# A change to a kernel

A Trainium2 kernel in raw Bass. Each change is traced through the code before it is run; then its result is given, and at the end why.

## The inputs

From the reference program:

~~~python
kernel_name = 'mk_adaln_ffn_d2_seqx_r4_4a1fcb'
~~~

The reference program's inputs, by name, type and shape:

~~~text
x: float32 [16, 256, 256]
itok_B_0_2: int32 [16]
itok_B_0_30: int32 [16]
L0_cond_W1: float32 [256, 64]
L0_cond_b1: float32 [64]
L0_cond_v: float32 [64]
L0_ffn_wg: float32 [32, 256]
L0_ffn_w1: float32 [32, 256, 256]
L0_ffn_w2: float32 [32, 256, 256]
L0_ffn_w3: float32 [32, 256, 256]
L0_ffn_sw1: float32 [256, 256]
L0_ffn_sw2: float32 [256, 256]
L0_ffn_sw3: float32 [256, 256]
L1_cond_W: float32 [32, 256, 256]
L1_cond_b: float32 [32, 256]
L1_ffn_ln1_g: float32 [256]
L1_ffn_ln1_b: float32 [256]
L1_ffn_Wqkv: float32 [256, 768]
L1_ffn_Wproj: float32 [256, 256]
L1_ffn_ln2_g: float32 [256]
L1_ffn_ln2_b: float32 [256]
L1_ffn_Wgate: float32 [256, 8]
L1_ffn_W1: float32 [8, 256, 1024]
L1_ffn_b1: float32 [8, 1024]
L1_ffn_W2: float32 [8, 1024, 256]
L1_ffn_b2: float32 [8, 256]
~~~

## The kernel

This version passes the check below. Parts that the changes do not touch are left out, as marked.

~~~python
from contextlib import ExitStack
import numpy as np
import concourse.bass as bass
from concourse import mybir
F32 = mybir.dt.float32
BF16 = mybir.dt.bfloat16
F32R = mybir.dt.float32r
I32 = mybir.dt.int32
U32 = mybir.dt.uint32
ALU = mybir.AluOpType
ACT = mybir.ActivationFunctionType
AX = mybir.AxisListType
P = 128
B, T, D = 16, 256, 256
N = B * T
NT = N // P
TB = T // P
DC = D // P
A0 = 64
E0, K0, G0, KG0 = 32, 4, 8, 4
CAP0 = int(1.25 * N * K0 / E0)
S0 = E0 * CAP0
# ... lines 23 to 26 left out
H, HD = 16, 16
HP = 32
HG = P // HP
NG = H // HG
EPS = 1e-5
NEG = -1e30
class Mark:
    def __init__(self, sem, value):
        self.sem, self.value = sem, value
class Queue:
    def __init__(self, new_sem, name):
        self.new_sem, self.name = new_sem, name
        self.steps, self.seen, self.last = [], {}, None
    def stage(self, what):
        self.sem, self.count = self.new_sem(f"{self.name}_{what}"), 0
    def wait(self, *marks):
        for m in marks:
            if m is not None and self.seen.get(id(m.sem), 0) < m.value:
                self.seen[id(m.sem)] = m.value
                self.steps.append(lambda e, m=m: e.wait_ge(m.sem, m.value))
    def run(self, fn, *marks):
        self.wait(*marks)
        self.steps.append(fn)
    def mark(self, fn, *marks):
        self.wait(*marks)
        self.count += 1
        self.last = Mark(self.sem, self.count)
        self.steps.append(lambda e, s=self.sem: fn(e).then_inc(s, 1))
        return self.last
    def chain(self, fn, *marks):
        return self.mark(fn, self.last, *marks)
    def play(self, engine):
        for step in self.steps:
            step(engine)
class Lane:
    def __init__(self, sem):
        self.sem, self.count = sem, 0
    def dma(self, queue, fn, *marks):
        queue.wait(*marks)
        self.count += 16
        queue.steps.append(lambda e: fn(e).then_inc(self.sem, 16))
        return Mark(self.sem, self.count)
def wide(ap, axis, shape):
    return ap.unsqueeze(axis).broadcast_to(shape)
def shape_constants():
    p = np.arange(P)
    ident = np.eye(P, dtype=np.float32)
    before = (p[:, None] < p[None, :]).astype(np.float32)
# ... lines 75 to 87 left out
    small = np.concatenate([
        np.tile(np.arange(G0), (P, 1)), np.tile(np.arange(E0), (P, 1)),
        np.tile(np.arange(E0) * CAP0 - S0, (P, 1)), np.tile(np.arange(E1) * CAP1 - S1, (P, 1)),
# ... lines 91 to 98 left out
def bass_adaln_ffn(nc, io, out, debug=None):
    ctx = ExitStack()
    with ctx:
        return _build(nc, ctx, io, out, debug)
def _build(nc, ctx, io, out, debug):
    def sem(name):
        return ctx.enter_context(nc.semaphore(name))
    def lanes(name, n):
        return [Lane(sem(f"{name}{i}")) for i in range(n)]
    def sb(name, shape, dt=F32, scope=ctx):
        return scope.enter_context(nc.sbuf_tensor(name, shape, dt))
    pe, act, dve, pool, sp = (Queue(sem, n) for n in ("pe", "act", "dve", "pool", "sp"))
    engines = [pe, act, dve, pool]
    def stage(name):
        for q in engines:
            q.stage(name)
    def meet(*queues):
        ends = [q.last for q in queues]
        for q in queues:
            q.wait(*ends)
    stage("pool0")
    PS = ctx.enter_context(nc.psum_tensor("banks", [P, 8, 512], F32))
    pooled = nc.dram_tensor("pooled", (N, D), F32, kind="Internal").ap()
    table0 = nc.dram_tensor("table0", (S0, 1), U32, kind="Internal").ap()
    done0 = nc.dram_tensor("done0", (S0 + 1, D), F32, kind="Internal").ap()
    normed = nc.dram_tensor("normed", (N + 1, D), F32, kind="Internal").ap()
    table1 = nc.dram_tensor("table1", (S1, 2), F32, kind="Internal").ap()
    X = sb("X", [P, NT, D])
    BIG = sb("BIG", [P, DC * N])
    XFT = BIG[:, :].rearrange("p (c n) -> p c n", c=DC)
    ident = sb("ident", [P, P])
    before = sb("before", [P, P])
# ... lines 131 to 154 left out
    def load_x(q, w):
        x_ready[q] = x_in[q].dma(sp, lambda e: e.dma_start(
            X[:, q * 8:q * 8 + w, :], x_v[:, q * 8:q * 8 + w, :]))
# ... lines 158 to 186 left out
    NXF = 4
    xf_out = lanes("xf_out", NXF)
    XF = sb("XF", [P, NXF, TB, D], scope=s)
# ... lines 190 to 224 left out
    M = {}
    def transposes(bank, src, waits):
        for c in range(DC):
            for t in range(TB):
                fn = lambda e, c=c, t=t: e.transpose(PS[:, bank, c * T + t * P:c * T + (t + 1) * P],
                                                     src(t)[:, c * P:(c + 1) * P], ident[:, :])
                if c == DC - 1 and t == TB - 1:
                    return pe.mark(fn, *waits)
                pe.run(fn, *waits)
    def bank2(bank, n=T):
        return PS[:, bank, :].rearrange("p (a n) -> p a n", n=n)
    def p_transpose(b):
        m = transposes(0, lambda t: X[:, TB * b + t, :], [c_base, x_ready[b // 4], M.get(("xT", b - 1))])
        M["xT", b] = act.mark(lambda e: e.activation(xT[:, b % 2, :, :], bank2(0), ACT.Copy), m, M.get(("hid", b - 2)))
    def p_hidden(b):
        for c in range(DC):
            fn = lambda e, c=c: e.matmul(PS[0:A0, 1, 0:T], w1c[:, c, :], xT[:, b % 2, c, :], start=(c == 0), stop=(c == DC - 1))
            if c < DC - 1:
                pe.run(fn, M["xT", b], M.get(("aT", b - 1)), c_cond)
        M["hid", b] = m = pe.mark(fn)
        M["aT", b] = act.mark(lambda e: e.activation(aT[:, b % 2, :], PS[0:A0, 1, 0:T], ACT.Tanh, bias=b1c[:, 0:1]),
                              m, c_cond, M.get(("sc", b - 2)))
    def p_mask(b):
        i = b % 2
        dve.mark(lambda e: e.scalar_tensor_tensor(mask[:, i, :, :], poolc[:, 1, :, :], kind[:, 0, b:b + 1],
                                                  poolc[:, 0, :, :], ALU.mult, ALU.add), M.get(("msc", b - 2)))
        M["mask", b] = dve.chain(lambda e: e.scalar_tensor_tensor(mask[:, i, :, :], poolc[:, 2, :, :], kind[:, 1, b:b + 1],
                                                                  mask[:, i, :, :], ALU.mult, ALU.add))
    def p_scores(b):
        i = b % 2
        M["sc", b] = m = pe.mark(lambda e: e.matmul(PS[:, 2, 0:T], vb[:, :], aT[:, i, :], start=True, stop=True),
                                 M["aT", b], m_vb, M.get(("msc", b - 1)))
        M["msc", b] = dve.mark(lambda e: e.tensor_tensor(msc[:, i, :, :], mask[:, i, :, :], wide(PS[:, 2, 0:T], 1, [P, TB, T]),
                                                         ALU.add), m, M["mask", b], M.get(("exp", b - 2)))
        m = dve.chain(lambda e: e.tensor_reduce(nmax[:, i, :], msc[:, i, :, :], AX.X, ALU.max, negate=True))
        for c in range(TB):
            m2 = act.mark(lambda e, c=c: e.activation(pr[:, i, c, :], msc[:, i, c, :], ACT.Exp, bias=nmax[:, i, c:c + 1],
                                                      accum_out=psum_[:, i, c:c + 1]), m, M.get(("prT_pe", b - 2)),
                          M.get(("pinv", b - 2)))
        M["exp", b] = m2
    def p_turn(b):
        i = b % 2
        m = None
        for lc in range(TB):
            for jc in range(TB):
                fn = lambda e, lc=lc, jc=jc: e.transpose(PS[:, 3, lc * T + jc * P:lc * T + (jc + 1) * P],
                                                         pr[:, i, jc, lc * P:(lc + 1) * P], ident[:, :])
                if lc == TB - 1 and jc == TB - 1:
                    m = pe.mark(fn)
                else:
                    pe.run(fn, M["exp", b], M.get(("prT", b - 1)))
        M["prT_pe", b] = m
# ... lines 277 to 279 left out
    def p_mix(b):
        i = b % 2
        for jc in range(TB):
            for lc in range(TB):
                fn = lambda e, jc=jc, lc=lc: e.matmul(PS[:, 4, jc * D:(jc + 1) * D], prT[:, i, lc, jc * P:(jc + 1) * P],
                                                      X[:, TB * b + lc, :], start=(lc == 0), stop=(lc == TB - 1))
                if jc == TB - 1 and lc == TB - 1:
                    M["mix", b] = m = pe.mark(fn)
                else:
                    pe.run(fn, M["prT", b], M.get(("XF", b - 1)))
        M["XF", b] = dve.mark(lambda e: e.tensor_tensor(XF[:, b % NXF, :, :], bank2(4), wide(pinv[:, i, :], 2, [P, TB, D]),
# ... lines 291 to 293 left out
    def p_turn_back(b):
        m = transposes(5, lambda t: XF[:, b % NXF, t, :], [M["XF", b], M.get(("XFT", b - 1))])
        M["XFT_pe", b] = m
        M["XFT", b] = act.mark(lambda e: e.activation(XFT[:, :, b * T:(b + 1) * T], bank2(5), ACT.Copy), m)
    R = 4
    class Router:
# ... lines 300 to 315 left out
        def choose(self, g, logits, m_logits):
            E, K, t0 = self.E, self.K, g * R
            S3 = [P, R, E]
            dve.chain(lambda e: e.tensor_reduce(self.nm[:, :], logits, AX.X, ALU.max, negate=True), m_logits)
            m = dve.chain(lambda e: e.tensor_tensor(self.sh[:, :, :], logits, wide(self.nm[:, :], 2, S3), ALU.add))
            m = act.mark(lambda e: e.activation(self.ex[:, :, :], self.sh[:, :, :], ACT.Exp), m)
            M["choose_free" + self.tag] = dve.last
            dve.wait(m)
            cand = self.ex
            if self.groups:
                G = self.groups
                dve.mark(lambda e: e.tensor_reduce(self.gs[:, :, :], self.ex[:, :, :].rearrange("p r (g k) -> p r g k", g=G),
                                                   AX.X, ALU.max))
                for r in range(R):
                    dve.chain(lambda e, r=r: e.max(self.gv[:, r, :], self.gs[:, r, :]))
                for r in range(R):
                    dve.chain(lambda e, r=r: e.max_index(self.gi[:, r, :], self.gv[:, r, :], self.gs[:, r, :]))
                dve.chain(lambda e: e.tensor_copy(self.gf[:, :, :], self.gi[:, :, :]))
                dve.chain(lambda e: e.tensor_tensor(self.ghit[:, :, :, :], wide(wide(iota[:, 0:G], 1, [P, R, G]), 2, [P, R, KG0, G]),
                                                    wide(self.gf[:, :, 0:KG0], 3, [P, R, KG0, G]), ALU.is_equal))
                dve.chain(lambda e: e.tensor_reduce(self.gk[:, :, :], self.ghit[:, :, :, :].rearrange("p r k g -> p r g k"),
                                                    AX.X, ALU.add))
                dve.chain(lambda e: e.tensor_scalar(self.gm[:, :, :], self.gk[:, :, :], -1.0, None, ALU.add))
                v4 = lambda a: a[:, :, :].rearrange("p r (g k) -> p r g k", g=G)
                SG = [P, R, G, E // G]
                dve.chain(lambda e: e.tensor_tensor(v4(self.cand), v4(self.ex), wide(self.gk[:, :, :], 3, SG), ALU.mult))
                dve.chain(lambda e: e.tensor_tensor(v4(self.cand), v4(self.cand), wide(self.gm[:, :, :], 3, SG), ALU.add))
                cand = self.cand
            for r in range(R):
                dve.chain(lambda e, r=r: e.max(self.tv[:, r, :], cand[:, r, :]))
            for r in range(R):
                dve.chain(lambda e, r=r: e.max_index(self.ti[:, r, :], self.tv[:, r, :], cand[:, r, :]))
            dve.chain(lambda e: e.tensor_copy(self.tf[:, :, :], self.ti[:, :, :]))
            S4 = [P, R, K, E]
            dve.chain(lambda e: e.tensor_tensor(self.hit[:, :, :, :], wide(wide(iota[:, 0:E], 1, S3), 2, S4),
                                                wide(self.tf[:, :, 0:K], 3, S4), ALU.is_equal))
            m_sel = dve.chain(lambda e: e.tensor_reduce(self.sel[:, :, :], self.hit[:, :, :, :].rearrange("p r k e -> p r e k"),
                                                        AX.X, ALU.add), M.get(("rank" + self.tag, g - 1)))
            m_cum = dve.chain(lambda e: e.tensor_copy(self.cum[:, 0, :], self.cum[:, R, :]))
            for r in range(R):
                m_cum = dve.chain(lambda e, r=r: e.tensor_tensor(self.cum[:, r + 1, :], self.cum[:, r, :], self.sel[:, r, :], ALU.add))
            M["sel" + self.tag, g] = m_cum
            dve.mark(lambda e: e.tensor_reduce(self.den[:, :], self.ex[:, :, :], AX.X, ALU.add))
            if self.groups:
                dve.mark(lambda e: e.tensor_reduce(self.top[:, :], self.tv[:, :, 0:K], AX.X, ALU.add))
                dve.chain(lambda e: e.scalar_tensor_tensor(self.den[:, :], self.den[:, :], 1e-9, self.top[:, :], ALU.mult, ALU.add))
            dve.chain(lambda e: e.reciprocal(self.den[:, :], self.den[:, :]))
            M["w" + self.tag, g] = dve.chain(lambda e: e.tensor_tensor(
                self.weights[:, t0:t0 + R, :], self.tv[:, :, 0:K], wide(self.den[:, :], 2, [P, R, K]), ALU.mult))
# ... lines 365 to 384 left out
    GB = R // TB
    scat0 = Lane(sem("scat0"))
    def p_logits(b):
        for t in range(TB):
            r = (TB * b + t) % R
            for c in range(DC):
# ... lines 391 to 393 left out
                if t == TB - 1 and c == DC - 1:
                    M["lg", b] = pe.mark(fn)
                else:
                    pe.run(fn, M["XFT", b], M.get("choose_free0"))
        if b % GB == GB - 1:
            router0.choose(b // GB, PS[:, 6, 0:R * E0].rearrange("p (r e) -> p r e", r=R), M["lg", b])
    def p_dispatch(b):
        if b % GB != GB - 1:
            return
        g = b // GB
        router0.rank(g, 7)
        for bb in range(b - GB + 1, b + 1):
            for t in range(TB):
                for k in range(K0):
                    M["scat0"] = scat0.dma(pool, lambda e, bb=bb, t=t, k=k: e.indirect_dma_start(
                        table0, bass.IndirectOffsetOnAxis(ap=slot0[:, TB * bb + t, k:k + 1], axis=0),
                        token[:, TB * bb + t:TB * bb + t + 1].bitcast(U32), None, bounds_check=S0 - 1, oob_is_err=False),
                        M["slot0", g], filled0, c_base)
# ... lines 412 to 429 left out
    NXE = 3
    CH = 512
    NCH = N // CH
# ... lines 433 to 442 left out
    def split(hi, lo, x, hi_marks, lo_marks=()):
        m_hi = act.mark(lambda e: e.activation(hi, x, ACT.Copy), *hi_marks)
        m_lo = dve.mark(lambda e: e.tensor_tensor(lo, x, hi.bitcast(F32), ALU.subtract), m_hi, *lo_marks)
        return m_hi, m_lo
    def product(o, a, b, start, stop, marked, *waits):
        for k, (i, j) in enumerate(((0, 0), (0, 1), (1, 0))):
            fn = lambda e, k=k, i=i, j=j: e.matmul(o, a[i], b[j], start=start and k == 0, stop=stop and k == 2,
                                                   skip_group_check=True)
            if marked and k == 2:
                return pe.mark(fn)
            pe.run(fn, *waits)
    parts = [(0, k) for k in range(NCH)] + [(n + 1, 0) for n in range(E0)]
    NPT = len(parts)
    W0, U, Dn = {}, {}, {}
    def load_w0(j):
        names = ("L0_ffn_sw1", "L0_ffn_sw3", "L0_ffn_sw2") if j == 0 else ("L0_ffn_w1", "L0_ffn_w3", "L0_ffn_w2")
        for i, name in enumerate(names):
            src = io[name] if j == 0 else io[name][j - 1]
            W0[j] = w_in[j % NW0].dma(sp, lambda e, i=i, src=src: e.dma_start(
                w0[:, j % NW0, i, :].rearrange("p (c f) -> p c f", c=DC), src.rearrange("(c p) f -> p c f", p=P)),
                *[M.get(("w_split", j - NW0, q)) for q in range(3)])
    def split_w(j, i):
        if j > E0:
            return
        flat = lambda t: t[:, j % 2, i, :, :].rearrange("p c f -> p (c f)")
        free = Dn.get(j - 2) if i == 2 else U.get(j - 2)
        _, M["w_split", j, i] = split(flat(hi_w), flat(lo_w), w0[:, j % NW0, i, :], [W0[j], free])
    for j in range(NW0):
# ... lines 471 to 473 left out
    XE, O = {}, {}
    def load_xe(n):
        for i in range(NS0):
            XE[n] = xe_in[n % NXE].dma(pool, lambda e, i=i: e.indirect_dma_start(
                xe[:, n % NXE, i, :], None, pooled, bass.IndirectOffsetOnAxis(ap=idx0[:, n, i:i + 1], axis=0)),
                m_idx0, *all_stored, M.get(("turned", n - NXE)))
    TURN, OUT = 4, 6
    t_free, o_free, free_h, hidden_free = [None] * 2, [None] * 2, [None] * 2, [None] * 2
    def tokens_x(k):
        i = k % 2
        for c in range(DC):
            _, M["x", k, c] = split(
                hi_x[:, i, c * CH:(c + 1) * CH], lo_x[:, i, c * CH:(c + 1) * CH], XFT[:, c, k * CH:(k + 1) * CH],
                [M.get(("up", k - 2))])
# ... lines 488 to 506 left out
    def up_unit(pt, hc, q, w):
        j, i = parts[pt][0], unit[0] % 2
        unit[0] += 1
        width = CH if j == 0 else CAP0
        for k in range(2):
            for c in range(DC):
# ... lines 513 to 522 left out
        def finish():
            dst = (slice(None), pt % 2, hc, slice(q * w, (q + 1) * w))
            _, M["h", pt, hc, q] = split(hi_h[dst], lo_h[dst], hidden[:, i, 0:w],
                                                            [m2, M.get(("down", pt - 2))])
            hidden_free[i] = M["h", pt, hc, q]
        flush()
        waiting.append(finish)
        M["up", pt] = U[j] = m
    def flush():
        while waiting:
            waiting.pop(0)()
    def down_pair(pt, u):
        j = parts[pt][0]
        n_tiles = (CH if j == 0 else CAP0) // P
        tiles = range(2 * u, min(2 * u + 2, n_tiles))
        if not tiles:
# ... lines 539 to 547 left out
        if j == 0:
            tt = parts[pt][1] * n_tiles + 2 * u
            o_free[u % 2] = dve.mark(lambda e: e.tensor_tensor(X[:, tt:tt + 2, :], X[:, tt:tt + 2, :], bank2(bank), ALU.add), m)
        else:
            n = j - 1
            o_free[u % 2] = M["res", n, u] = dve.mark(lambda e: e.tensor_copy(
                res[:, n % 2, 2 * u:2 * u + w, :], PS[:, bank, 0:w * D].rearrange("p (a n) -> p a n", n=D)), m, O.get(n - 2))
        M["down", pt] = Dn[j] = m
    def store_res(n):
        O[n] = res_out[n % 2].dma(sp, lambda e: e.dma_start(
            done0[n * CAP0:(n + 1) * CAP0, :].rearrange("(p s) d -> p s d", p=P), res[:, n % 2, :, :]),
            *[M["res", n, u] for u in range(3)])
    for i in range(3):
        split_w(0, i)
    load_w0(NW0)
    tokens_x(0)
    for n in range(2):
        load_xe(n)
    for pt in range(NPT + 1):
        if pt < NPT:
            j, k = parts[pt]
            if j:
                for h in range(4):
                    up_unit(pt, h // 2, h % 2, CAP0 // 2)
                    if h < 2:
                        split_w(j + 1, h)
                if j + 1 < E0:
                    load_xe(j + 1)
            else:
                for h in range(2):
                    up_unit(pt, h, 0, CH)
                    if k == NCH - 1:
                        split_w(1, h)
        flush_now = pt >= NPT - 1
        if flush_now:
            flush()
        nxt = pt + 1
        turning = nxt < NPT and parts[nxt][0] > 0
        if turning:
            turn_xe(parts[nxt][0] - 1, range(2))
        elif nxt < NPT:
            tokens_x(nxt)
        if pt > 0:
            down_pair(pt - 1, 0)
        if turning:
            turn_xe(parts[nxt][0] - 1, range(2, 3))
        if pt > 0:
            down_pair(pt - 1, 1)
            down_pair(pt - 1, 2)
            if parts[pt - 1][0]:
                store_res(parts[pt - 1][0] - 1)
        if pt < NPT and (j or k == NCH - 1):
            split_w(j + 1, 2)
            if j + 1 + NW0 <= E0:
                load_w0(j + 1 + NW0)
    all_done0 = [O[E0 - 2], O[E0 - 1]]
    layer0.close()
    stage("attn")
    meet(pe, act, dve, pool)
    region = ExitStack()
    ctx.enter_context(region)
    s = region
    ends = (pe.last, act.last, dve.last, pool.last)
    for q in (sp, pool, act, dve):
        q.wait(*ends, *all_done0)
    NGA = 2
    G0b = sb("G0b", [P, NGA, TB, K0, D], scope=s)
    WS = sb("WS", [P, 2, DC, D], scope=s)
    BS = sb("BS", [P, 2, D], scope=s)
    wqkv = sb("wqkv", [P, DC, 3 * D], scope=s)
    wproj = sb("wproj", [P, DC, D], scope=s)
    wgate = sb("wgate", [P, DC, E1], scope=s)
    lng = sb("lng", [P, 4, DC], scope=s)
    ropec = sb("ropec", [P, TB, 2, 2, HD // 2], scope=s)
    causal_f = sb("causal_f", [P, P], scope=s)
    causal = sb("causal", [P, HG, P], BF16, scope=s)
    ident_b = sb("ident_b", [P, P], BF16, scope=s)
    x1T = sb("x1T", [P, DC, T], scope=s)
    XC = sb("XC", [P, 3, TB, D], scope=s)
    st = sb("st", [P, 2, TB, 6], scope=s)
    mv = sb("mv", [P, 2, TB, 2], scope=s)
    ve = sb("ve", [P, 2, TB], scope=s)
    rs = sb("rs", [P, 2, TB], scope=s)
    xn = sb("xn", [P, TB, D], scope=s)
    hT1 = sb("hT1", [P, DC, T], scope=s)
    NP_ = 4
    QK = sb("QK", [P, TB, 2, H, NP_, HD], F32R, s)
    VP = sb("VP", [P, 2, TB, H, HP], scope=s)
    rm = sb("rm", [P, 2, 2, 2, H, HD], scope=s)
    HQ = P // (NP_ * HD)
    qT = sb("qT", [P, NG, HG // HQ, T], F32R, s)
    kT = sb("kT", [P, NG, HG // HQ, T], F32R, s)
    NPN = 2
    smax = sb("smax", [P, NPN, 2 * HG], scope=s)
    PN = sb("PN", [P, NPN, 3, 512], scope=s)
    PT = sb("PT", [P, NPN, 3, 512], scope=s)
    oT = sb("oT", [P, 2, NG, T], scope=s)
    rsum = sb("rsum", [P, TB, H], scope=s)
    at = sb("at", [P, TB, H, HD], scope=s)
    atT = sb("atT", [P, DC, T], scope=s)
    XR = sb("XR", [P, 2, TB, D], scope=s)
    NXN = 2
    XN2 = sb("XN2", [P, NXN, TB, D], scope=s)
    h2T = atT
    lgs = sb("lgs", [P, R * E1], scope=s)
    router1 = Router(region, "1", E1, K1, 0, CAP1, base1, w_pick1, slot1)
    gat0 = lanes("gat0_", NGA)
    ws_in = lanes("ws_in", 2)
    scat1 = Lane(sem("scat1"))
    xn_out = lanes("xn_out", NXN)
    base_out = Lane(sem("base_out"))
    attn_in = Lane(sem("attn_in"))
    out_v = out.rearrange("b (c p) d -> p (b c) d", p=P)
    for dst, src in ((causal_f[:, :], io["c_causal"]),
                     (wqkv[:, :, :], io["L1_ffn_WqkvT"].rearrange("(c p) f -> p c f", p=P)),
                     (wproj[:, :, :], io["L1_ffn_Wproj"].rearrange("(c p) f -> p c f", p=P)),
                     (wgate[:, :, :], io["L1_ffn_Wgate"].rearrange("(c p) f -> p c f", p=P)),
                     (lng[:, :, :], io["ln_cols"]), (ropec[:, :, :, :, :], io["c_rope"])):
        c_attn = attn_in.dma(sp, lambda e, d=dst, s_=src: e.dma_start(d, s_))
    W_all = io["L1_cond_W"].rearrange("c i o -> (c i) o")
    w1e_in = lanes("w1e_in", 2)
    W1E = {}
    def load_w1e(n, *marks):
        v = BIG[:, (n % 2) * N:(n % 2 + 1) * N]
        w1e_in[n % 2].dma(sp, lambda e: e.dma_start(v[:, 0:DC * F1].rearrange("p (c f) -> p c f", c=DC),
                                                    io["L1_ffn_W1"][n].rearrange("(c p) f -> p c f", p=P)), *marks)
        W1E[n] = w1e_in[n % 2].dma(sp, lambda e: e.dma_start(v[:, DC * F1:].rearrange("p (c f) -> p c f", f=D),
                                                             io["L1_ffn_W2"][n].rearrange("(c p) f -> p c f", p=P)))
    load_w1e(0)
    load_w1e(1)
    errands = []
    def run_errands(n):
        for _ in range(min(n, len(errands))):
            errands.pop(0)()
    def gather(b):
        def result(t, k):
            M["g0", b] = gat0[b % NGA].dma(pool, lambda e: e.indirect_dma_start(
                G0b[:, b % NGA, t, k, :], None, done0,
                bass.IndirectOffsetOnAxis(ap=slot0[:, TB * b + t, k:k + 1], axis=0)), M.get(("comb", b - NGA)), fill_end)
        def matrix(c):
            ws_in[b % 2].dma(pool, lambda e: e.indirect_dma_start(
                WS[:, b % 2, c, :], None, W_all, bass.IndirectOffsetOnAxis(ap=cat_row[:, b, c:c + 1], axis=0)),
                M.get(("xc_pe", b - 2)))
        def bias():
            M["ws", b] = ws_in[b % 2].dma(pool, lambda e: e.indirect_dma_start(
                BS[:, b % 2, :], None, io["L1_cond_b"], bass.IndirectOffsetOnAxis(ap=cat_id[:, b:b + 1], axis=0)),
                M.get(("xc", b - 2)))
        for t in range(TB):
            for k in range(K0):
                errands.append(lambda t=t, k=k: result(t, k))
        for c in range(DC):
            errands.append(lambda c=c: matrix(c))
        errands.append(bias)
    gather(0)
    run_errands(8)
    m_vp0 = pool.mark(lambda e: e.memset(VP[:, :, :, :, :], 0.0))
    m_vp0 = pool.mark(lambda e: e.memset(VP[:, :, :, :, HD:HD + 1], 1.0), m_vp0)
    run_errands(99)
    gather(1)
    run_errands(99)
    for j in range(HG):
        dve.mark(lambda e, j=j: e.tensor_copy(causal[:, j, :], causal_f[:, :]), c_attn)
    m_causal = dve.mark(lambda e: e.tensor_copy(ident_b[:, :], ident[:, :]))
    TBANK, OBANK, LBANK = 3, 5, 6
    light_free = [None, None]
    lcount = [0]
    def light():
        i = lcount[0] % 2
        lcount[0] += 1
        return i, LBANK + i, light_free[i]
    def combine(b, half=None):
        for t in range(TB) if half is None else (half,):
            tt = TB * b + t
            for k in range(K0):
                M["comb", b] = dve.chain(lambda e, t=t, k=k, tt=tt: e.scalar_tensor_tensor(
                    X[:, tt, :], G0b[:, b % NGA, t, k, :], w_pick0[:, tt, k:k + 1], X[:, tt, :], ALU.mult, ALU.add),
                    M["g0", b])
    def a_turn(b):
        i, bank, free = light()
        m = transposes(bank, lambda t: X[:, TB * b + t, :], [M["comb", b], free])
        light_free[i] = M["x1T", b] = act.mark(lambda e: e.activation(x1T[:, :, :], bank2(bank), ACT.Copy),
                                               m, M.get(("xc_pe", b - 1)))
    def tokens_by(bank, src, w, waits):
        for t in range(TB):
            for c in range(DC):
                fn = lambda e, t=t, c=c: e.matmul(PS[:, bank, t * D:(t + 1) * D], src[:, c, t * P:(t + 1) * P], w(c),
                                                  start=(c == 0), stop=(c == DC - 1))
                if t == TB - 1 and c == DC - 1:
                    return pe.mark(fn)
                pe.run(fn, *waits)
    pending = []
    def run_pending():
        while pending:
            pending.pop(0)()
    def norm(src, j, dst, dst_free, then):
        for t in range(TB):
            dve.mark(lambda e, t=t: e.bn_stats(st[:, j, t, :], src[:, t, :]), dve.last)
        for t in range(TB):
            dve.chain(lambda e, t=t: e.bn_aggr(mv[:, j, t, :], st[:, j, t, :]))
        m = dve.chain(lambda e: e.tensor_scalar(ve[:, j, :], mv[:, j, :, 1], EPS, None, ALU.add))
        m = pool.mark(lambda e: e.tensor_tensor(rs[:, j, :], ve[:, j, :], nhalf[:, :], ALU.pow), m, m_nhalf)
        def scale():
            for t in range(TB):
                m2 = dve.mark(lambda e, t=t: e.tensor_scalar(dst[:, t, :], src[:, t, :], mv[:, j, t, 0:1], rs[:, j, t:t + 1],
                                                             ALU.subtract, ALU.mult), m, *dst_free)
            then(m2)
        pending.append(scale)
    def a_matrix(b):
        i, bank, free = light()
        M["xc_pe", b] = m = tokens_by(bank, x1T, lambda c: WS[:, b % 2, c, :], [M["x1T", b], M["ws", b], free])
        light_free[i] = M["xc", b] = dve.mark(lambda e: e.tensor_tensor(
            XC[:, b % 3, :, :], bank2(bank), wide(BS[:, b % 2, :], 1, [P, TB, D]), ALU.add), m, M.get(("xr", b - 3)))
        norm(XC[:, b % 3, :, :], 0, xn, [M.get(("xn_pe", b - 1))], lambda m: M.update({("xn", b): m}))
    def affine_turn(src, waits, j, dst, dst_free):
        i, bank, free = light()
        m = transposes(bank, src, [*waits, free])
        for c in range(DC):
            light_free[i] = act.mark(lambda e, c=c: e.activation(
                dst[:, c, :], PS[:, bank, c * T:(c + 1) * T], ACT.Identity,
                bias=lng[:, j + 1, c:c + 1], scale=lng[:, j, c:c + 1]), m, dst_free, c_attn)
        return m, light_free[i]
    def a_norm_turn(b):
        M["xn_pe", b], M["hT1", b] = affine_turn(lambda t: xn[:, t, :], [M["xn", b]], 0, hT1, M.get(("v_pe", b - 1)))
    def a_qk(b, t):
        i, bank, free = light()
        for c in range(DC):
            fn = lambda e, c=c: e.matmul(PS[:, bank, :], hT1[:, c, t * P:(t + 1) * P], wqkv[:, c, 0:2 * D],
                                         start=(c == 0), stop=(c == DC - 1))
            if c < DC - 1:
                pe.run(fn, M["hT1", b], free, c_attn)
        m = pe.mark(fn)
        halves = "p q (h a f) -> p q (h a) f"
        src = PS[:, bank, :].rearrange("p (q h f) -> p q h f", q=2, f=HD // 2)
        for cs in range(2):
            m1 = dve.mark(lambda e, cs=cs: e.tensor_tensor(
                rm[:, t, cs, :, :, :].rearrange("p q h (a f) -> p q (h a) f", a=2), src,
                wide(ropec[:, t, cs, :, :], 2, [P, 2, 2 * H, HD // 2]), ALU.mult), m, M.get(("qk_split", b - 1, t)), c_attn)
        light_free[i] = m1
        h8 = HD // 2
        dst = rm[:, t, 0, :, :, :]
        pool.mark(lambda e: e.tensor_tensor(dst[:, :, :, 0:h8], rm[:, t, 0, :, :, 0:h8], rm[:, t, 1, :, :, h8:], ALU.subtract),
                  m1)
        M["qk", b, t] = pool.mark(lambda e: e.tensor_tensor(
            dst[:, :, :, h8:], rm[:, t, 1, :, :, 0:h8], rm[:, t, 0, :, :, h8:], ALU.add))
    def a_split_qk(b, t):
        for q in range(2):
            x = wide(rm[:, t, 0, q, :, :], 2, [P, H, 2, HD])
            hi, lo = ((QK[:, t, q, :, 0::2, :], QK[:, t, q, :, 1::2, :]) if q == 0 else
                      (QK[:, t, q, :, 0:2, :], QK[:, t, q, :, 2:4, :]))
            _, M["qk_split", b, t] = split(hi, lo, x, [M["qk", b, t], M.get(("qk_pe", b - 1))])
    def a_v(b):
        i, bank, free = light()
        M["v_pe", b] = m = tokens_by(bank, hT1, lambda c: wqkv[:, c, 2 * D:3 * D], [M["hT1", b], free])
        light_free[i] = M["vp", b] = act.mark(lambda e: e.activation(
            VP[:, b % 2, :, :, 0:HD], PS[:, bank, :].rearrange("p (t h f) -> p t h f", t=TB, h=H), ACT.Copy), m,
            m_vp0, M.get(("pv", b - 2)))
    def a_turn_heads(b, q, g):
        i, bank, free = light()
        for x in range(HG // HQ):
            for t in range(TB):
                h0 = g * HG + x * HQ
                fn = lambda e, x=x, t=t, h0=h0: e.transpose(
                    PS[:, bank, x * T + t * P:x * T + (t + 1) * P],
                    QK[:, t, q, h0:h0 + HQ, :, :].rearrange("p h s f -> p (h s f)").bitcast(F32), ident[:, :])
                if not (x == HG // HQ - 1 and t == TB - 1):
                    pe.run(fn, M["qk_split", b, 0], M["qk_split", b, 1], free)
        M["qk_pe", b] = m = pe.mark(fn)
        if q == 0:
            light_free[i] = M["qT", b, g] = act.mark(lambda e: e.activation(
                qT[:, g, :, :], bank2(bank), ACT.Copy), m, M.get(("scores", b - 1, g)))
        else:
            light_free[i] = M["kT", b, g] = dve.mark(lambda e: e.tensor_copy(
                kT[:, g, :, :], bank2(bank)), m, M.get(("scores", b - 1, g)))
    s_free = [None] * 3
    def open_masked(b, g, part, o, mask):
        pe.run(lambda e: e.matmul(o, ident_b[:, :], mask, start=True, stop=False, skip_group_check=True),
               s_free[part], m_causal, M["qT", b, g], M["kT", b, g])
    def scores(b, g):
        slot = g % NPN
        rows_ = P // HQ
        head = lambda t_, j, c0, c1: t_[(j % HQ) * rows_:(j % HQ + 1) * rows_, g, j // HQ, c0:c1]
        marks = [None] * 3
        for r in range(HQ):
            open_masked(b, g, r, PS[:, r, :].rearrange("p (x h k) -> p x h k", x=2, h=2)[:, :, 1, :], causal[:, 0:2, :])
            for x in range(2):
                fn = lambda e, x=x, r=r: e.matmul(PS[:, r, x * T:(x + 1) * T], head(qT, r + 2 * x, P, T), head(kT, r + 2 * x, 0, T),
                                                  start=False, stop=True, skip_group_check=True)
                if x == 0:
                    pe.run(fn)
            marks[r] = pe.mark(fn)
            if r == 0:
                open_masked(b, g, 2, PS[:, 2, :].rearrange("p (x k) -> p x k", x=HG), causal[:, :, :])
            pe.wait(marks[2])
            for j in (r, r + 2):
                fn = lambda e, j=j: e.matmul(PS[:, 2, j * P:(j + 1) * P], head(qT, j, 0, P), head(kT, j, 0, P),
                                             start=False, stop=True, skip_group_check=True)
                if j == r:
                    pe.run(fn)
            marks[2] = pe.mark(fn)
        for part in range(3):
            heads_, col = (2, 2 * part) if part < 2 else (HG, HG)
            M["smax", b, g, part] = dve.mark(lambda e, part=part, col=col, heads_=heads_: e.tensor_reduce(
                smax[:, slot, col:col + heads_], PS[:, part, :].rearrange("p (x k) -> p x k", x=heads_), AX.X, ALU.max, negate=True),
                marks[part], M.get(("exp", slot)))
        M["scores", b, g] = pe.last
    def exponentials(b, g, part):
        slot = g % NPN
        heads_, width, col = (2, T, 2 * part) if part < 2 else (HG, P, HG)
        for x in range(heads_):
            s_free[part] = act.mark(lambda e, x=x: e.activation(
                PN[:, slot, part, x * width:(x + 1) * width], PS[:, part, x * width:(x + 1) * width], ACT.Exp,
                bias=smax[:, slot, col + x:col + x + 1]), M["smax", b, g, part], M.get(("turned_p", slot)))
        M["exp", slot] = M["exp", b, g] = s_free[part]
    t_free1 = [None, None]
    tcount = [0]
    def turn_p(b, g, part):
        slot = g % NPN
        i = tcount[0] % 2
        tcount[0] += 1
        bank = TBANK + i
        if part < 2:
            srcs = []
            for x in range(2):
                j = part + 2 * x
                srcs += [PN[:, slot, 2, j * P:(j + 1) * P], PN[:, slot, part, x * T:x * T + P]]
        else:
            srcs = [PN[:, slot, j % 2, (j // 2) * T + P:(j // 2 + 1) * T] for j in range(HG)]
        for k, src in enumerate(srcs):
            fn = lambda e, k=k, src=src: e.transpose(PS[:, bank, k * P:(k + 1) * P], src, ident[:, :])
            if k < HG - 1:
                pe.run(fn, M["exp", b, g], t_free1[i])
        m = pe.mark(fn)
        if part < 2:
            t_free1[i] = act.mark(lambda e: e.activation(PT[:, slot, part, :], PS[:, bank, :], ACT.Copy), m, M.get(("pv", slot)))
        else:
            t_free1[i] = dve.mark(lambda e: e.tensor_copy(PT[:, slot, part, :], PS[:, bank, :]), m, M.get(("pv", slot)))
        M["PT", b, g, part] = t_free1[i]
        M["turned_p", slot] = m
    o_free1 = [None]
    def values(b, g):
        slot = g % NPN
        for j in range(HG):
            hh = g * HG + j
            rows_ = slice(HP * j, HP * (j + 1))
            pe.run(lambda e, hh=hh, j=j, rows_=rows_: e.matmul(
                PS[rows_, OBANK, 0:T], VP[:, b % 2, 0, hh, :], PT[:, slot, j % 2, (j // 2) * T:(j // 2 + 1) * T],
                start=True, stop=False, skip_group_check=True), *[M["PT", b, g, q] for q in range(3)], o_free1[0], M["vp", b])
            fn = lambda e, hh=hh, j=j, rows_=rows_: e.matmul(
                PS[rows_, OBANK, P:T], VP[:, b % 2, 1, hh, :], PT[:, slot, 2, j * P:(j + 1) * P],
                start=False, stop=True, skip_group_check=True)
            if j < HG - 1:
                pe.run(fn)
        M["pv", b] = M["pv", slot] = m = pe.mark(fn)
        o_free1[0] = M["oT", b] = act.mark(lambda e: e.activation(oT[:, b % 2, g, :], PS[:, OBANK, 0:T], ACT.Copy), m, M.get(("o_pe", b - 2)))
    def a_outputs(b, t):
        i, bank, free = light()
        for g in range(NG):
            fn = lambda e, g=g: e.transpose(PS[:, bank, g * P:(g + 1) * P], oT[:, b % 2, g, t * P:(t + 1) * P], ident[:, :])
            if g < NG - 1:
                pe.run(fn, M["oT", b], free)
        M["o_pe", b] = m = pe.mark(fn)
        v = PS[:, bank, :].rearrange("p (h f) -> p h f", h=H)
        dve.mark(lambda e: e.reciprocal(rsum[:, t, :], v[:, :, HD]), m)
        light_free[i] = M["at", b] = dve.chain(lambda e: e.tensor_tensor(
            at[:, t, :, :], v[:, :, 0:HD], wide(rsum[:, t, :], 2, [P, H, HD]), ALU.mult), M.get(("at_pe", b - 1)))
    def a_out_turn(b):
        i, bank, free = light()
        M["at_pe", b] = m = transposes(bank, lambda t: at[:, t, :, :].rearrange("p h f -> p (h f)"), [M["at", b], free])
        light_free[i] = M["atT", b] = act.mark(lambda e: e.activation(atT[:, :, :], bank2(bank), ACT.Copy), m, M.get(("proj", b - 1)), M.get(("lg1", b - 1)))
    def a_proj(b):
        i, bank, free = light()
        M["proj", b] = m = tokens_by(bank, atT, lambda c: wproj[:, c, :], [M["atT", b], free])
        j = b % 2
        light_free[i] = M["xr", b] = dve.mark(lambda e: e.tensor_tensor(XR[:, j, :, :], bank2(bank), XC[:, b % 3, :, :], ALU.add),
                                              m, M.get(("base", b - 2)))
        def store(m2):
            M["xn2", b] = m2
            M["xn_out", b] = xn_out[b % NXN].dma(sp, lambda e: e.dma_start(
                normed[b * T:(b + 1) * T, :].rearrange("(c p) d -> p c d", p=P), XN2[:, b % NXN, :, :]), m2)
        norm(XR[:, j, :, :], 1, XN2[:, b % NXN, :, :], [M.get(("xn_out", b - NXN)), M.get(("xn2_pe", b - NXN))], store)
        M["base", b] = pool.mark(lambda e: e.tensor_tensor(X[:, TB * b:TB * b + TB, :], X[:, TB * b:TB * b + TB, :], XR[:, j, :, :], ALU.add),
                                 M["xr", b])
        M["base_out"] = base_out.dma(sp, lambda e: e.dma_start(out_v[:, TB * b:TB * b + TB, :], X[:, TB * b:TB * b + TB, :]), M["base", b])
    def a_gate_turn(b):
        M["xn2_pe", b], M["h2T", b] = affine_turn(lambda t: XN2[:, b % NXN, t, :], [M["xn2", b]], 2, h2T, M.get(("lg1", b - 1)))
    def a_gate(b):
        i, bank, free = light()
        for t in range(TB):
            for c in range(DC):
                fn = lambda e, t=t, c=c: e.matmul(PS[:, bank, t * E1:(t + 1) * E1], h2T[:, c, t * P:(t + 1) * P], wgate[:, c, :],
                                                  start=(c == 0), stop=(c == DC - 1))
                if not (t == TB - 1 and c == DC - 1):
                    pe.run(fn, M["h2T", b], free)
        M["lg1", b] = pe.mark(fn)
        half = (b % GB) * TB * E1
        light_free[i] = dve.mark(lambda e: e.tensor_copy(lgs[:, half:half + TB * E1], PS[:, bank, 0:TB * E1]), M["lg1", b], dve.last)
        if b % GB == GB - 1:
            router1.choose(b // GB, lgs[:, :].rearrange("p (r e) -> p r e", r=R), dve.last)
    def a_dispatch(b):
        if b % GB != GB - 1:
            return
        g = b // GB
        i, bank, free = light()
        pe.wait(free)
        router1.rank(g, bank)
        light_free[i] = M["slot1", g]
        def entry(tt, k):
            M["scat1"] = scat1.dma(pool, lambda e: e.indirect_dma_start(
                table1, bass.IndirectOffsetOnAxis(ap=slot1[:, tt, k:k + 1], axis=0),
                pair1[:, tt, k, :], None, bounds_check=S1 - 1, oob_is_err=False), M["slot1", g], M["w1", g], m_pair, filled1)
        for tt in range(g * R, (g + 1) * R):
            for k in range(K1):
                errands.append(lambda tt=tt, k=k: entry(tt, k))
    def light_stages(b, g, gap):
        run_pending()
        for f, off in PLAN[g, gap]:
            if 0 <= b + off < B and not (b < 0 and f is gather):
                f(b + off)
        run_errands(2)
    turn = lambda q, g: lambda b: a_turn_heads(b, q, g)
    PLAN = {
        (0, 0): [(a_turn, 1), (turn(0, 1), 0)], (0, 1): [(a_gate, -2)],
        (0, 2): [(a_matrix, 1), (turn(1, 1), 0)], (0, 3): [(a_dispatch, -2)],
        (1, 0): [(a_norm_turn, 1), (turn(0, 2), 0)], (1, 1): [(lambda b: a_qk(b, 0), 1)],
        (1, 2): [(lambda b: a_qk(b, 1), 1), (turn(1, 2), 0)],
        (1, 3): [(lambda b: combine(b, 0) if b > 1 else None, 2), (lambda b: a_outputs(b, 0), -1), (lambda b: a_outputs(b, 1), -1)],
        (2, 0): [(a_out_turn, -1), (turn(0, 3), 0)], (2, 1): [(a_v, 1), (turn(1, 3), 0)],
        (2, 2): [(a_proj, -1), (lambda b: a_split_qk(b, 0), 1)],
        (2, 3): [(lambda b: combine(b, 1) if b > 1 else None, 2), (lambda b: a_split_qk(b, 1), 1)],
        (3, 0): [], (3, 1): [(a_gate_turn, -1)],
        (3, 2): [(turn(0, 0), 1), (gather, 3)], (3, 3): [(turn(1, 0), 1)],
    }
    combine(0)
    combine(1)
    gather(2)
    for g in range(NG):
        for gap in range(4):
            light_stages(-1, g, gap)
    for b in range(B + 2):
        for g in range(NG):
            b1, g1 = (b, g - 1) if g >= 1 else (b - 1, g - 1 + NG)
            b2, g2 = (b, g - 2) if g >= 2 else (b - 1, g - 2 + NG)
            if b < B:
                scores(b, g)
            light_stages(b, g, 0)
            if b < B:
                exponentials(b, g, 0)
            if 0 <= b1 < B:
                turn_p(b1, g1, 0)
                turn_p(b1, g1, 1)
            if b < B:
                exponentials(b, g, 1)
            light_stages(b, g, 1)
            if 0 <= b1 < B:
                turn_p(b1, g1, 2)
            if b < B:
                exponentials(b, g, 2)
            light_stages(b, g, 2)
            if 0 <= b2 < B:
                values(b2, g2)
            light_stages(b, g, 3)
    run_errands(99)
    region.close()
    stage("experts1")
    meet(pe, act, dve, pool)
    region = ExitStack()
    ctx.enter_context(region)
    s = region
    ends = (pe.last, act.last, dve.last, pool.last)
    all_normed = [M["xn_out", b] for b in range(B - NXN, B)]
    for q in (sp, pool, act, dve):
        q.wait(*ends, *all_normed, M["base_out"])
    HS = 512
    NH = CAP1 // HS
    NS1 = HS // P
    FC = F1 // P
    tab = sb("tab", [P, E1, CAP1 // P, 2], scope=s)
    xe1 = X[:, 0:3 * NS1, :].rearrange("p (u i) d -> p u i d", u=3)
    res1 = X[:, 3 * NS1:6 * NS1, :].rearrange("p (u i) d -> p u i d", u=3)
    hi_w1, lo_w1 = (sb(n, [P, 2, 2 * DC * F1], F32R, s) for n in ("hi_w1", "lo_w1"))
    hi_x1, lo_x1 = (sb(n, [P, 2, DC, HS], F32R, s) for n in ("hi_x1", "lo_x1"))
    hi_h1, lo_h1 = (sb(n, [P, FC, HS], F32R, s) for n in ("hi_h1", "lo_h1"))
    x1 = sb("x1", [P, 2, HS], scope=s)
    NHF = 3
    hidden1 = sb("hidden1", [P, NHF, HS], scope=s)
    b1s = sb("b1s", [P, E1, FC], scope=s)
    b2s = sb("b2s", [P, 2, D], scope=s)
    lng1 = sb("lng1", [P, 4, DC], scope=s)
    xe1_in = lanes("xe1_in", 3)
    b2_in = lanes("b2_in", 2)
    res1_out = lanes("res1_out", 3)
    tab_in = Lane(sem("tab_in")).dma(sp, lambda e: e.dma_start(
        tab[:, :, :, :], table1.rearrange("(e p i) w -> p e i w", e=E1, p=P)), M["scat1"])
    e1_in = Lane(sem("e1_in"))
    e1_in.dma(sp, lambda e: e.dma_start(b1s[:, :, :], io["b1_cols"]))
    c_e1 = e1_in.dma(sp, lambda e: e.dma_start(lng1[:, :, :], io["ln_cols"]))
    units = [(n, h) for n in range(E1) for h in range(NH)]
    X1, B2, O1 = {}, {}, {}
    def who(n, h, i):
        return tab[:, n, h * NS1 + i, 0:1].bitcast(U32)
    def load1(u):
        n, h = units[u]
        for i in range(NS1):
            X1[u] = xe1_in[u % 3].dma(pool, lambda e, i=i: e.indirect_dma_start(
                xe1[:, u % 3, i, :], None, normed, bass.IndirectOffsetOnAxis(ap=who(n, h, i), axis=0)),
                tab_in, M.get(("t1", u - 3)), fill_end)
        if h == 0:
            B2[n] = b2_in[n % 2].dma(sp, lambda e: e.dma_start(b2s[:, n % 2, :], io["L1_ffn_b2"][n].partition_broadcast(P)),
                                     M.get(("r1", u - NH - 1)))
    NWQ = 8
    WQ = 2 * DC * F1 // NWQ
    def split_w1(n, k):
        if n >= E1:
            return
        cols = slice(k * WQ, (k + 1) * WQ)
        free = M.get(("u1", NH * (n - 1) - 1)) if k < NWQ // 2 else M.get(("d1", NH * (n - 1) - 1))
        _, M["w1_split", n] = split(hi_w1[:, n % 2, cols], lo_w1[:, n % 2, cols],
                                    BIG[:, (n % 2) * N + k * WQ:(n % 2) * N + (k + 1) * WQ], [W1E[n], free])
    tb_free, x1_free = [None, None], [None, None]
    def turn1(u):
        for c in range(DC):
            for i in range(NS1):
                fn = lambda e, c=c, i=i: e.transpose(PS[:, c, i * P:(i + 1) * P], xe1[:, u % 3, i, c * P:(c + 1) * P], ident[:, :])
                if i < NS1 - 1:
                    pe.run(fn, X1[u], tb_free[c])
            m = pe.mark(fn)
            tb_free[c] = dve.mark(lambda e, c=c: e.tensor_scalar(
                x1[:, c, :], PS[:, c, :], lng1[:, 2, c:c + 1], lng1[:, 3, c:c + 1], ALU.mult, ALU.add),
                m, c_e1, x1_free[c])
            _, M["x1eT", u, c] = split(hi_x1[:, u % 2, c, :], lo_x1[:, u % 2, c, :], x1[:, c, :],
                                       [tb_free[c], M.get(("u1", u - 2))])
            x1_free[c] = M["x1eT", u, c]
        M["t1", u] = m
    ub_free, hf_free = [None] * 3, [None] * NHF
    ub = [0]
    waiting1 = []
    def up1(u):
        n, h = units[u]
        for f in range(FC):
            k, hs = ub[0] % 3, ub[0] % NHF
            ub[0] += 1
            for c in range(DC):
                col = c * F1 + f * P
                m = product(PS[:, 2 + k, :], [t[:, n % 2, col:col + P] for t in (hi_w1, lo_w1)],
                            [t[:, u % 2, c, :] for t in (hi_x1, lo_x1)], c == 0, c == DC - 1, c == DC - 1,
                            M["w1_split", n], M["x1eT", u, 0], M["x1eT", u, 1], ub_free[k])
            ub_free[k] = mh = act.mark(lambda e, f=f, k=k, hs=hs: e.activation(
                hidden1[:, hs, :], PS[:, 2 + k, :], ACT.Gelu, bias=b1s[:, n, f:f + 1]), m, c_e1, hf_free[hs])
            def finish(f=f, hs=hs, mh=mh):
                _, M["h1", u, f] = split(hi_h1[:, f, :], lo_h1[:, f, :], hidden1[:, hs, :], [mh, M.get(("d1", u - 1))])
                hf_free[hs] = M["h1", u, f]
            if waiting1:
                waiting1.pop()()
            waiting1.append(finish)
            if f % 2:
                split_w1(n + 1, h * NWQ // 2 + f // 2)
        waiting1.pop()()
        M["u1", u] = m
    db_free = [None, None]
    def down1(u):
        n, h = units[u]
        for f in range(FC):
            for i in range(NS1):
                col = DC * F1 + f * D
                last = f == FC - 1 and i % 2 == 1
                m = product(PS[:, 5 + i // 2, (i % 2) * D:(i % 2 + 1) * D], [t[:, f, i * P:(i + 1) * P] for t in (hi_h1, lo_h1)],
                            [t[:, n % 2, col:col + D] for t in (hi_w1, lo_w1)], f == 0 and i % 2 == 0, last, last,
                            M["h1", u, f], db_free[i // 2])
                if last:
                    done(u, i // 2, m)
        M["d1", u] = m
    def done(u, q, m):
        n, h = units[u]
        db_free[q] = M["r1", u] = dve.mark(lambda e: e.tensor_tensor(
            res1[:, u % 3, 2 * q:2 * q + 2, :], bank2(5 + q), wide(b2s[:, n % 2, :], 1, [P, 2, D]), ALU.add),
            m, B2[n], O1.get(u - 3))
        for i in range(2 * q, 2 * q + 2):
            mg = dve.mark(lambda e, i=i: e.tensor_scalar(res1[:, u % 3, i, :], res1[:, u % 3, i, :],
                                                         tab[:, n, h * NS1 + i, 1:2], None, ALU.mult), M["r1", u])
            O1[u] = res1_out[u % 3].dma(pool, lambda e, i=i: e.indirect_dma_start(
                out_rows, bass.IndirectOffsetOnAxis(ap=who(n, h, i), axis=0), res1[:, u % 3, i, :], None,
                bounds_check=N - 1, oob_is_err=False, compute_op=ALU.add),
                mg, M["base_out"], *[O1.get(v) for v in range(u - 2 - h, u - h)])
    out_rows = out.rearrange("b t d -> (b t) d")
    load1(0)
    load1(1)
    for k in range(NWQ):
        split_w1(0, k)
    turn1(0)
    for u in range(len(units)):
        n, h = units[u]
        up1(u)
        if u + 1 < len(units):
            turn1(u + 1)
        if u + 2 < len(units):
            load1(u + 2)
        down1(u)
        if h == NH - 1 and n + 2 < E1:
            load_w1e(n + 2, M["w1_split", n])
    sp.wait(*[O1[u] for u in range(len(units) - 3, len(units))], M["base_out"], fill_end, filled0, filled1,
            *all_done0, *all_stored, *all_normed, M["scat0"], M["scat1"])
    region.close()
    block = ctx.enter_context(nc.Block())
    @block.sync
    def _(e):
        sp.play(e)
    @block.gpsimd
    def _(e):
        pool.play(e)
    @block.tensor
    def _(e):
        pe.play(e)
    @block.scalar
    def _(e):
        act.play(e)
    @block.vector
    def _(e):
        dve.play(e)
# ... lines 1166 to 1179 left out
def kernel(**inputs):
    import concourse.bacc as _bacc
    from concourse.bass_utils import run_bass_kernel_spmd as _run
    nc = _bacc.Bacc("TRN2", target_bir_lowering=False, num_devices=1)
    arrays = lay_out(inputs)
    io = {k: nc.dram_tensor(f"in_{k}", v.shape, mybir.dt.from_np(v.dtype), kind="ExternalInput").ap() for k, v in arrays.items()}
    out = nc.dram_tensor("out_0", (B, T, D), F32, kind="ExternalOutput").ap()
    bass_adaln_ffn(nc, io, out)
    r = _run(nc, [{f"in_{k}": v for k, v in arrays.items()}], core_ids=[0])
    return r.results[0]["out_0"]
~~~

## The check

Each version is built for the chip and then run in the instruction-level simulator with its race detector on. The run must end, and the outputs must be finite and agree with the reference within bounds. A version can fail by a data race, a semaphore race, a deadlock, NaN or inf, wrong values, a read of memory that it has not written, or a refusal by the build. The simulator fills memory that was never written with NaN and refuses most reads of bytes that still belong to an earlier tile. The race detector takes semaphore waits and drains, with what follows from them, as order. Queue order serves between TensorE's matmuls and transposes, except in the row-tile case below; on another engine it does not order a compute instruction's write after an earlier compute instruction's read, whatever the distance. It also counts as data races, when nothing orders them, two engines on one PSUM bank and 32-partition quadrant, reads included; two matmuls from different row tiles of one tiling mode into one bank and quadrant; and two Pool instructions in which different Q7 cores both read or both write the same 16 partitions, the cores being counted from each operand's start partition. A wait on an engine's compute instruction covers its earlier compute instructions. Most reads of SBUF or PSUM bytes last written under another tensor's name are refused, padding included.

## Change 1, to the kernel above

~~~diff
--- before.py
+++ after.py
@@ -735,10 +735,11 @@
                 if t == TB - 1 and c == DC - 1:
                     return pe.mark(fn)
                 pe.run(fn, *waits)
-    pending = []
+    pending = [[], []]
     def run_pending():
-        while pending:
-            pending.pop(0)()
+        pending.append([])
+        for f in pending.pop(0):
+            f()
     def norm(src, j, dst, dst_free, then):
         for t in range(TB):
             dve.mark(lambda e, t=t: e.bn_stats(st[:, j, t, :], src[:, t, :]), dve.last)
@@ -751,7 +752,7 @@
                 m2 = dve.mark(lambda e, t=t: e.tensor_scalar(dst[:, t, :], src[:, t, :], mv[:, j, t, 0:1], rs[:, j, t:t + 1],
                                                              ALU.subtract, ALU.mult), m, *dst_free)
             then(m2)
-        pending.append(scale)
+        pending[-1].append(scale)
     def a_matrix(b):
         i, bank, free = light()
         M["xc_pe", b] = m = tokens_by(bank, x1T, lambda c: WS[:, b % 2, c, :], [M["x1T", b], M["ws", b], free])
@@ -941,6 +942,7 @@
         M["lg1", b] = pe.mark(fn)
         half = (b % GB) * TB * E1
         light_free[i] = dve.mark(lambda e: e.tensor_copy(lgs[:, half:half + TB * E1], PS[:, bank, 0:TB * E1]), M["lg1", b], dve.last)
+    def a_choose(b):
         if b % GB == GB - 1:
             router1.choose(b // GB, lgs[:, :].rearrange("p (r e) -> p r e", r=R), dve.last)
     def a_dispatch(b):
@@ -965,17 +967,24 @@
                 f(b + off)
         run_errands(2)
     turn = lambda q, g: lambda b: a_turn_heads(b, q, g)
+    turn = lambda q, g: lambda b: a_turn_heads(b, q, g)
     PLAN = {
-        (0, 0): [(a_turn, 1), (turn(0, 1), 0)], (0, 1): [(a_gate, -2)],
-        (0, 2): [(a_matrix, 1), (turn(1, 1), 0)], (0, 3): [(a_dispatch, -2)],
-        (1, 0): [(a_norm_turn, 1), (turn(0, 2), 0)], (1, 1): [(lambda b: a_qk(b, 0), 1)],
-        (1, 2): [(lambda b: a_qk(b, 1), 1), (turn(1, 2), 0)],
-        (1, 3): [(lambda b: combine(b, 0) if b > 1 else None, 2), (lambda b: a_outputs(b, 0), -1), (lambda b: a_outputs(b, 1), -1)],
-        (2, 0): [(a_out_turn, -1), (turn(0, 3), 0)], (2, 1): [(a_v, 1), (turn(1, 3), 0)],
-        (2, 2): [(a_proj, -1), (lambda b: a_split_qk(b, 0), 1)],
-        (2, 3): [(lambda b: combine(b, 1) if b > 1 else None, 2), (lambda b: a_split_qk(b, 1), 1)],
-        (3, 0): [], (3, 1): [(a_gate_turn, -1)],
-        (3, 2): [(turn(0, 0), 1), (gather, 3)], (3, 3): [(turn(1, 0), 1)],
+        (0, 0): [(lambda b: combine(b, 0) if b > 1 else None, 2), (a_turn, 1), (turn(0, 1), 0)],
+        (0, 1): [(a_gate_turn, -2)],
+        (0, 2): [(a_matrix, 1), (turn(1, 1), 0)],
+        (0, 3): [(a_gate, -2)],
+        (1, 0): [(a_choose, -2), (turn(0, 2), 0)],
+        (1, 1): [(a_norm_turn, 1)],
+        (1, 2): [(turn(1, 2), 0)],
+        (1, 3): [(lambda b: a_qk(b, 0), 1)],
+        (2, 0): [(lambda b: combine(b, 1) if b > 1 else None, 2), (lambda b: a_outputs(b, 0), -1), (lambda b: a_outputs(b, 1), -1)],
+        (2, 1): [(turn(0, 3), 0), (lambda b: a_qk(b, 1), 1)],
+        (2, 2): [(turn(1, 3), 0), (a_out_turn, -1)],
+        (2, 3): [(a_dispatch, -2), (a_v, 1)],
+        (3, 0): [(lambda b: a_split_qk(b, 0), 1), (lambda b: a_split_qk(b, 1), 1), (a_proj, -1)],
+        (3, 1): [],
+        (3, 2): [(turn(0, 0), 1), (gather, 3)],
+        (3, 3): [(turn(1, 0), 1)],
     }
     combine(0)
     combine(1)
~~~

### Trace

1. The hunks, in order.
   - `pending` becomes a list of two lists. `run_pending` appends an empty list and runs the oldest one.
   - `norm` puts `scale` on `pending[-1]`. This concerns `mv`, `rs`, `xn`, `XN2` and the keys ("xn", b) and ("xn2", b).
   - `a_gate` loses the router call, which moves to `a_choose` (`lgs`, DVE).
   - `turn` is defined twice.
   - `PLAN` is reordered. It touches the light banks 6 and 7, `atT`/`h2T`, `hT1`, `rm`, `QK`, `VP`, `lgs`, `G0b`, the `gat0` lanes and the errands.

2. Pending delay. `a_matrix` at (0,2) puts `scale` in the last of two lists. The call at (0,3) runs the other list and the call at (1,0) runs this one. `a_norm_turn` at (1,1) then finds M["xn", b]. `a_proj` at (3,0) has its `scale` run at (3,2), and `a_gate_turn` at the next (0,1) finds M["xn2", b]. For block 15, `a_proj` is at b=16 and its `scale` also runs at b=16. No key is missing. Before `mv` is rewritten, `bn_stats` waits on `dve.last`, which covers the earlier `scale` reads.

3. `atT` and `h2T` are the same bytes. For block c:
   - b=c+1: `a_out_turn` writes at (2,2) and `a_proj` reads at (3,0).
   - b=c+2: `a_gate_turn` writes at (0,1), `a_gate` reads at (0,3), and `a_out_turn(c+1)` writes at (2,2) with ("proj", c) and ("lg1", c), both already set.

   The gate turn's ACT write waits on a PE mark issued after the projection matmuls, so that mark covers their reads. The sharing holds.

4. `lgs`: does `a_choose` at (1,0) still precede the next overwrite? For odd c it runs at b=c+2, and the next `a_gate` is at (0,3) of the following iteration and waits on `dve.last`. `choose` receives `dve.last`, which is later than the copy. `a_dispatch` at (2,3) follows `choose`, so M["sel1", g] and M["w1", g] exist. The last one, c=15, is at b=17, inside `range(B + 2)`. Parts of `rank` are left out, and only its order is judged.

5. `QK`, `rm`, `hT1` and `VP`.
   - `a_norm_turn` (1,1) precedes `a_qk` at (1,3) and (2,1), and `a_v` at (2,3) comes last, so ("v_pe", b-1) covers all PE reads of `hT1`.
   - `a_split_qk` at (3,0) follows the last head turns of the current block, at (2,1) and (2,2), so ("qk_pe", b-1) is the final one. turn(0,0) at (3,2) follows both splits.
   - `values(b-1, 3)` is issued under g=1, before `a_outputs` at (2,0) and before `a_v`, so the `oT` and `pv` marks are final.
   - turn(1,3) at (2,2) precedes `scores(b, 3)`.

   Nothing is lost here.

6. Errands against `combine`. `gather(c)` appends 8 `result` errands (t=0 with k=0..3, then t=1 with k=0..3), two `matrix` and one `bias`. `light_stages` runs the plan first and then `run_errands(2)`. Before the change, from (3,2), eight results had been issued by the end of (0,1), and `combine(b, 0)` came at (1,3). Now it stands first in (0,0).

7. First trips. `gather(2)` is queued before the b=-1 stages, and 11 errands drain long before `combine(2, 0)` at b=0 (0,0). Its mark is the eighth, so it is whole. At b=0 (3,2) `gather(3)` is queued on an empty list. That stage issues t0k0 and t0k1, and (3,3) issues t0k2 and t0k3. At b=1 (0,0) `combine(3, 0)` reads `M["g0", 3]`, which is the fourth DMA's mark. Does it cover the bytes it reads? In number, yes: t=0 has exactly four.

8. Value of that wait. `gat0[1]` received 8×16=128 from `gather(1)`, so the fourth DMA's mark is 192 and the eighth's is 256. The errands at the end of (0,0) and (0,1) queue t1k0..k3 on the same lane. They wait only on `M.get(("comb", b - NGA))`, that is combine(1), and on `fill_end`. Nothing makes them wait for DVE to pass `wait_ge(gat0[1], 192)`, so all eight can be in flight. The Trainium skill, on DMA bandwidth and descriptors, says each engine posts its own +1 and that, with two DMAs in flight on one semaphore, the later one's early increments can fill the count before the earlier one has landed. So 192 can be met by different increments, and DVE may read a `G0b` slice that has not landed. Does another wait close it? The `combine` chain adds only `dve.last`, so none does.

9. Printed lanes that passed: `ws_in`, `w1e_in`, `attn_in`, `xe_in` and `e1_in` are waited on after the last DMA of their batch. Step 8's wait inside a batch is therefore new.

10. A backlog case. `a_dispatch` at (2,3) for odd c, from b=3, queues 4·K1 entries, and 6 are issued by the end of (3,1). K1 is in left-out lines. With K1=2, two remain at (3,2), so `gather` has issued only k=0 and k=1 of t=0 by `combine(6, 0)` at b=4. Then k=2 and k=3 would be read with their DMAs emitted later and unordered: a data race. It depends on K1 and comes after b=1.

11. `combine(c, 1)` at (2,0): between the first gather errand and this point at least 20 errand slots pass, so all eight results are normally queued and the mark is final. `a_matrix` at b=c-1 finds M["ws", c] set. The second `turn` definition repeats the first.

12. Weighing. The keys, the aliased `atT`, the head turns and the router order survive the new plan. The failing place is the early `combine(3, 0)`, which waits for 192 on a lane where four more DMAs are free to add to the count. It is met first and does not depend on K1. The later `G0b` data race ranks behind it, though a detector that held same-queue DMA increments to be ordered would report that one instead. The forecast is a semaphore race on `gat0`.

Verdict before the run: it fails with a semaphore race (chance of passing: 8 in 100).

### Result

The version failed with a semaphore race.

~~~text
SemaphoreRace: DVE (I-19373) waits for semaphore $136 gat0_1 >= 192, which can be met by Pool (I-1540) (incremented it to 144), Pool (I-1543) (incremented it to 160), Pool (I-1546) (incremented it to 176), Pool (I-1549) (incremented it to 192) and also by Pool (I-1552) (incremented it to 208), Pool (I-1555) (incremented it to 224), Pool (I-1558) (incremented it to 240), Pool (I-1561) (incremented it to 256): on hardware the wait may pass after either.
~~~

## Trying a fix

Step 8 found it: `combine(3, 0)` at (0, 0) waits for `gat0_1` 192, I-1549's mark, while I-1552 to I-1561 add up to 256. The repair needs all eight gathers issued first; (1, 3) also absorbs step 10's backlog, which separate lanes would not.

~~~diff
--- before.py
+++ after.py
@@ -970,5 +970,5 @@
     turn = lambda q, g: lambda b: a_turn_heads(b, q, g)
     PLAN = {
-        (0, 0): [(lambda b: combine(b, 0) if b > 1 else None, 2), (a_turn, 1), (turn(0, 1), 0)],
+        (0, 0): [(a_turn, 1), (turn(0, 1), 0)],
         (0, 1): [(a_gate_turn, -2)],
         (0, 2): [(a_matrix, 1), (turn(1, 1), 0)],
@@ -977,5 +977,5 @@
         (1, 1): [(a_norm_turn, 1)],
         (1, 2): [(turn(1, 2), 0)],
-        (1, 3): [(lambda b: a_qk(b, 0), 1)],
+        (1, 3): [(lambda b: combine(b, 0) if b > 1 else None, 2), (lambda b: a_qk(b, 0), 1)],
         (2, 0): [(lambda b: combine(b, 1) if b > 1 else None, 2), (lambda b: a_outputs(b, 0), -1), (lambda b: a_outputs(b, 1), -1)],
         (2, 1): [(turn(0, 3), 0), (lambda b: a_qk(b, 1), 1)],
~~~

Nine errand calls, 18 slots, run from (3, 2) through (1, 2). Eight results fit even behind ten leftover router entries, so both halves wait for the final 256 of `gather(3)`, and later blocks likewise. The next gather on that lane waits for the finished combine. No semaphore or space is added. A fault in the left-out `rank` lines or the reordered plan could still show, but the printed marks hold, so a pass is likely. Chance of passing: 88 in 100.

The patched version passed the check.

The pass fits the cause and bears out the forecast; the patched version was not run on a chip. The patch cures the fault: all eight results are issued before `combine(b, 0)`. It gives up that half's early place, returning it to (1, 3); the other moves stay. With no backlog, (0, 2) would serve, and so would a lane per half; with two leftover entries, (0, 3). That (1, 3) absorbs the backlog holds for up to ten leftovers, which rests on K1.

## Why change 1 failed

Among DMA increments like these, one that a wait did not count is safe only when it is ordered after the wait or after the increments that the wait counted. The message applies this rule, and the Trainium skill's page on DMA bandwidth and descriptors gives the reason. Before the change, `combine(b, 0)` stood at (1, 3), after the whole batch, so its mark was the last on the lane until a gather that waits for this combine.

A chip could be harmed: the skill page reports stale reads on trn2 from a shared count in one test program, and here the stale bytes would be those of `G0b`.

The trace in hindsight. The verdict before the run was right, and step 8 decided it. Step 10 rests on K1, which is not printed. With K1 = 2 its count holds: 8 entries less 6 leave 2, so `combine(6, 0)` would see two results in the failing version. In the patched version the nine gaps from (3, 2) to (1, 2) give 18 slots for 2 + 8 errands, so that fault is absent at K1 = 2. The failing run stopped at the first fault and does not confirm step 10. Step 4 left the unprinted parts of `rank` open, and the pass settles them for the checker only, with `a_choose` still at (1, 0).

To carry over. When a plan moves a consumer relative to DMAs issued a few at a time on one semaphore, count how many of the batch are issued at the new place. A mark taken mid-batch is unsafe if the remaining DMAs are ordered neither after the consumer's wait nor after the increments which that wait counts.
